# A change to a kernel

A Trainium2 kernel in Tile for eight cores. Each change is traced through the code before it is run; then its result is given, and at the end why.

## The inputs

From the reference program:

~~~python
kernel_name = 'mk_flamingo_gated_d1_seqx_r4_f5d297'
~~~

The reference program's inputs, by name, type and shape, before any split over the cores:

~~~text
x: bfloat16 [4, 512, 512]
ctx_512: bfloat16 [4, 512, 128]
g_xattn: bfloat16 [1]
g_ffn: bfloat16 [1]
L0_xattn_W: bfloat16 [1, 256]
L0_xattn_b: bfloat16 [1]
L0_ffn_w1: bfloat16 [1408, 512]
L0_ffn_w2: bfloat16 [1408, 512]
L0_ffn_w3: bfloat16 [512, 1408]
~~~

## The kernel

This version passes the check below.

~~~python
from concourse import bass, mybir
from concourse.replica_groups import get_cc_xor_peer_info
ACT = mybir.ActivationFunctionType
OP = mybir.AluOpType
AX = mybir.AxisListType
BF = mybir.dt.bfloat16
F32 = mybir.dt.float32
F16 = mybir.dt.float16
I16 = mybir.dt.int16
P = 128
D = 512
H = 1408
NJ = 11
NW = 1408 * 512
MAGIC = 1536.0
def input_shard_spec():
    return {
        "x": (("core_a", "core_b"), "hbm", None),
        "ctx_512": (("core_a", "core_b"), None, None),
        "L0_ffn_w1": (("core_a", "core_b", "hbm"), None),
        "L0_ffn_w2": (("core_a", "core_b", "hbm"), None),
        "L0_ffn_w3": (("core_a", "core_b", "hbm"), None),
    }
def kernel(tc, ins, outs):
    nc = tc.nc
    V, S, G, T, SP = nc.vector, nc.scalar, nc.gpsimd, nc.tensor, nc.sync
    out = outs[0]
    out_rows = out.rearrange("b s d -> (b s) d")
    groups = [list(range(8))]
    cgroups = [(0, 4), (4, 8), (8, 11)]
    from contextlib import ExitStack
    with ExitStack() as es:
        sb = es.enter_context(tc.sbuf_pool(name="sb", bufs=1))
        ps = es.enter_context(tc.psum_pool(name="ps", bufs=1))
        def st(shape, dt, name):
            return sb.tile(shape, dt, name=name)
        def dep(frm, to):
            tc.add_manual_dep(
                frm.ins, to.ins.name,
                mybir.DependencyInfo(mybir.DependencyClass.Sync, mybir.DependencyReason.DATA), reason="order",
            )
        xb = st([P, 2, D], BF, "xb")
        xv = ins["x"][0].rearrange("(t p) d -> p t d", p=P)
        ctxn = st([P, 4, P], BF, "ctxn")
        wn = [st([88, 2, D], BF, f"wn{i}") for i in range(2)]
        w3n = st([64, H], BF, "w3n")
        gsb = st([P, 3], BF, "gsb")
        wcol = st([P, 2], BF, "wcol")
        def bc1(nm):
            return ins[nm].rearrange("(a o) -> a o", a=1).partition_broadcast(P)
        for i in range(2):
            SP.dma_start(out=wn[i][:], in_=ins[f"L0_ffn_w{i + 1}"].rearrange("(a p) d -> p a d", p=88))
        SP.dma_start(out=w3n[:], in_=ins["L0_ffn_w3"][:, :])
        SP.dma_start(out=ctxn[:], in_=ins["ctx_512"][0].rearrange("(p q) c -> p q c", q=4))
        SP.dma_start(out=wcol[:], in_=ins["L0_xattn_W"][0].rearrange("(c p) -> p c", p=P))
        SP.dma_start(out=xb[:, 0, :], in_=xv[:, 0, :])
        SP.dma_start(out=xb[:, 1, :], in_=xv[:, 1, :])
        E_ = mybir.EngineType
        es.enter_context(tc.manual_schedule(engines={E_.PE, E_.DVE, E_.Activation, E_.Pool}))
        onesb = st([P, 512], BF, "onesb")
        V.memset(onesb[:], 1.0)
        idb = st([P, P], BF, "idb")
        G.affine_select(idb[:], onesb[:, 0:P], pattern=[[1, P]], compare_op=OP.is_equal, fill=0.0, base=0, channel_multiplier=-1)
        G.dma_start(out=gsb[:, 1:2], in_=bc1("g_xattn"))
        G.dma_start(out=gsb[:, 0:1], in_=bc1("L0_xattn_b"))
        G.dma_start(out=gsb[:, 2:3], in_=bc1("g_ffn"))
        warm = st([P, 2], F32, "warm")
        S.activation(warm[:, 0:1], onesb[:, 0:1], ACT.Silu)
        ones = st([P, P], F32, "ones")
        V.memset(ones[:], 1.0 / NW)
        nhalf = st([P, 1], F32, "nhalf")
        V.memset(nhalf[:], -0.5)
        nmag = st([P, 1], F32, "nmag")
        V.memset(nmag[:], -MAGIC)
        mag = st([P, 1], F32, "mag")
        V.memset(mag[:], MAGIC)
        idh = st([P, P], F16, "idh")
        wsum = st([P, 6], F32, "wsum")
        V.memset(wsum[:], 0.0)
        part = st([P, 6], F32, "part")
        sm = ps.tile([P, 512], F32, name="sm", tag="sm")
        def warmup(n):
            for i in range(n):
                T.matmul(sm[:, 64:512], onesb[:, 0:P], onesb[:, 0:448], start=True, stop=True)
        every = st([P, 8, 6], F32, "every")
        w1all = [st([P, 8, 4, n], BF, f"w1all{a}") for a, n in enumerate((64, 112))]
        w2all = [st([P, 8, 4, n], BF, f"w2all{a}") for a, n in enumerate((64, 112))]
        w3all = st([P, 8, NJ, 64], BF, "w3all")
        recv = [st([P, 7, n], BF, f"recv{i}") for i, n in enumerate((256, 256, 256, 256))]
        cc = es.enter_context(
            tc.collective(
                replica_groups=groups,
                shared_outs=[every[:], w1all[0][:], w1all[1][:], w2all[0][:], w2all[1][:], w3all[:]] + [r[:] for r in recv],
                sems=10,
            )
        )
        pidG = G.partition_id()
        hm = st([P, 2], F32, "hm")
        G.memset(hm[:], 0.0)
        G.memset(hm[:, bass.ds(pidG % 2, 1)], 1.0)
        c = st([P, 2, D], F32, "c")
        xq = st([P, 2, D], F16, "xq")
        xT = st([P, 2, 4, P], BF, "xT")
        stt = st([P, 2, 6], F32, "stt")
        sx = st([P, 2], F32, "sx")
        nmean = st([P, 1], F32, "nmean")
        mv = st([P, 2, 2], F32, "mv")
        rr = st([P, 2], F32, "rr")
        rr2_ = st([P, 2], F32, "rr2")
        xc = st([P, 2, D], F32, "xc")
        sc_ = st([P, 2, D], F32, "sc_")
        mx = st([P, 2], F32, "mx")
        isx = st([P, 2], F32, "isx")
        ss = st([P, 2], F32, "ss")
        nk = st([P, 2], F32, "nk")
        nm4 = st([P, 2], F32, "nm4")
        nmt = st([P, 2], F32, "nmt")
        junk = st([P, D], F32, "junk")
        s12 = st([P, 2, 2], F32, "s12")
        fl2 = st([P, 2], F32, "fl2")
        kk = st([P, 2], F32, "kk")
        wm = st([P, 3], F32, "wm")
        ws = st([P, 3], F32, "ws")
        tg = st([P, 2], F32, "tg")
        k3 = st([P, 1], F32, "k3")
        k4 = st([P, 1], F32, "k4")
        k3d = st([P, 1], F32, "k3d")
        th = st([P, 2, D], F32, "th")
        thm = st([P, 2], F32, "thm")
        c1k = st([P, 2, D], F32, "c1k")
        wq = [[st([P, 4, n], BF, f"wq{i}{a}") for a, n in enumerate((64, 112))] for i in range(2)]
        w3q = st([P, NJ * 64], BF, "w3q")
        wi = es.enter_context(tc.sbuf_pool(name="wi", bufs=4))
        def c1_(t):
            return slice(t, t + 1)
        def bn(t):
            V.bn_stats(stt[:, t, :], xb[:, t, :])
        def aggr(t):
            c1 = c1_(t)
            V.bn_aggr(mv[:, t, :], stt[:, t, :])
        def aggr2(t):
            c1 = c1_(t)
            if t == 0:
                V.tensor_scalar(rr[:, c1], mv[:, t, 1:2], 1e-5, None, op0=OP.add)
            else:
                G.tensor_scalar(rr[:, c1], sx[:, 1:2], 1.0 / D, 1e-5, op0=OP.mult, op1=OP.add)
            G.tensor_tensor(rr[:, c1], rr[:, c1], nhalf[:], op=OP.pow)
        def sum1():
            S.activation(junk[:], xb[:, 1, :], ACT.Copy, accum_out=sx[:, 0:1])
            G.tensor_scalar(nmean[:], sx[:, 0:1], -1.0 / D, 0.0, op0=OP.mult, op1=OP.add)
            G.tensor_scalar(mv[:, 1, 0:1], sx[:, 0:1], 1.0 / D, 0.0, op0=OP.mult, op1=OP.add)
        def sq1():
            S.activation(junk[:], xb[:, 1, :], ACT.Square, bias=nmean[:], accum_out=sx[:, 1:2])
        def rr2(t):
            c1 = c1_(t)
            (V, G)[t].tensor_scalar(rr2_[:, c1], rr[:, c1], k4[:], 1.0, op0=OP.mult, op1=OP.add)
        def nm4_(t):
            (V, G)[t].tensor_scalar(nm4[:, c1_(t)], mv[:, t, 0:1], k4[:], -1.0, op0=OP.mult, op1=OP.mult)
        def nmt_(t):
            (V, G)[t].tensor_scalar(nmt[:, c1_(t)], thm[:, c1_(t)], k3d[:], mv[:, t, 0:1], op0=OP.mult, op1=OP.subtract)
        def tanh(t):
            S.activation(th[:, t, :], psj[:], ACT.Tanh, bias=sib[:, t : t + 1], scale=0.5, accum_out=thm[:, t : t + 1])
        def shift(t):
            c1 = c1_(t)
            (V, G)[t].tensor_scalar(nk[:, c1], rr[:, c1], nm4[:, c1], nmt[:, c1], op0=OP.mult, op1=OP.add)
        def xcenter(t, a=0, b=D):
            S.activation(xc[:, t, a:b], xb[:, t, a:b], ACT.Identity, scale=rr2_[:, t : t + 1], bias=nk[:, t : t + 1])
        def cadd(t, a=0, b=D):
            V.scalar_tensor_tensor(c[:, t, a:b], th[:, t, a:b], k3[:], xc[:, t, a:b], op0=OP.mult, op1=OP.add)
        def csq(t):
            S.activation(junk[:], c[:, t, :], ACT.Square, accum_out=ss[:, c1_(t)])
        def cmax(t):
            V.tensor_reduce(mx[:, c1_(t)], c[:, t, :], axis=AX.X, op=OP.max, apply_absolute_value=True)
        def xinv(t):
            c1 = c1_(t)
            V.tensor_scalar(mx[:, c1], mx[:, c1], 3.1622777e-11, 1.0 / 127.0, op0=OP.max, op1=OP.mult)
        def xinv2(t):
            c1 = c1_(t)
            V.reciprocal(isx[:, c1], mx[:, c1])
        def xquant(t, a=0, b=D):
            V.tensor_scalar(xq[:, t, a:b], c[:, t, a:b], isx[:, c1_(t)], MAGIC, op0=OP.mult, op1=OP.add)
        def xtrans(t, k0=0, k1=4):
            tp = ps.tile([P, 1024], F16, name="b", tag="b", bufs=7)
            for k in range(k0, k1):
                T.transpose(tp[:, (k - k0) * P : (k - k0 + 1) * P], xq[:, t, k * P : (k + 1) * P], idh[:])
            return tp
        def xevac(t, tp, k0=0, k1=4):
            dst = xT[:, t, k0:k1].rearrange("p k m -> p (k m)")
            V.tensor_scalar(dst, tp[:, 0 : (k1 - k0) * P], MAGIC, None, op0=OP.subtract)
        def xrms(t):
            c1 = c1_(t)
            V.tensor_scalar(ss[:, c1], ss[:, c1], (1.0 + 1e-6) / D, 1e-11, op0=OP.mult, op1=OP.add)
            G.tensor_tensor(ss[:, c1], ss[:, c1], nhalf[:], op=OP.pow)
        def xscales(t):
            c1 = c1_(t)
            V.tensor_scalar(s12[:, t, :], wm[:, 0:2], ss[:, c1], mx[:, c1], op0=OP.mult, op1=OP.mult)
        def xtail():
            for t in range(2):
                V.reciprocal(fl2[:, c1_(t)], s12[:, t, 1:2])
            for t in range(2):
                V.tensor_scalar(amx[:, t, 2:3], fl2[:, c1_(t)], 1e-8, None, op0=OP.mult)
            for t in range(2):
                V.tensor_scalar(kk[:, c1_(t)], nmt[:, c1_(t)], -1.0, k3[:], op0=OP.mult, op1=OP.add)
            for t in range(2):
                V.tensor_scalar(s22[:, c1_(t)], s12[:, t, 1:2], s12[:, t, 1:2], 1.0 / H, op0=OP.mult, op1=OP.mult)
            for t in range(2):
                V.tensor_scalar(ypre[:, c1_(t)], s12[:, t, 1:2], wm[:, 2:3], tg[:, 1:2], op0=OP.mult, op1=OP.mult)
            for t in range(2):
                G.tensor_scalar(c1k[:, t, :], c[:, t, :], kk[:, c1_(t)], 1.0, op0=OP.add, op1=OP.mult)
        gate = st([P, 2, H], F32, "gate")
        av = st([P, 2, H], F32, "av")
        amx = st([P, 2, 5], F32, "amx")
        asq = st([P, 2, 3], F32, "asq")
        junk2 = st([P, 512], F32, "junk2")
        pcs = [(0, 0, 8, 0, 64), (1, 0, 4, 64, 176), (1, 4, 8, 64, 176), (1, 4, 6, 64, 176), (1, 6, 8, 64, 176)]
        def uview(tile_, t, g):
            a, r0, r1, i0, i1 = pcs[g]
            return tile_[:, t, :].rearrange("p (r i) -> p r i", i=176)[:, r0:r1, i0:i1]
        def piece_mm(t, wall, g):
            a, r0, r1, i0, i1 = pcs[g]
            n = (r1 - r0) * (i1 - i0)
            pu = ps.tile([P, 512], F32, name="b", tag="b", bufs=7)
            pv = pu[:, 0:n].rearrange("p (r i) -> p r i", r=r1 - r0)
            for k in range(4):
                T.matmul(pv, xT[:, t, k, :], wall[a][:, r0:r1, k, :], start=(k == 0), stop=(k == 3))
            return pv
        def gmm(t, g):
            pv = piece_mm(t, w1all, g)
            S.activation(uview(gate, t, g), pv, ACT.Silu, scale=s12[:, t, 0:1])
        def umm(t, g, pv=None):
            pv = piece_mm(t, w2all, g) if pv is None else pv
            V.tensor_tensor(uview(av, t, g), pv, uview(gate, t, g), op=OP.mult)
        def umax(t, g):
            m = (0, 1, 3, 3, 4)[g]
            V.tensor_reduce(amx[:, t, m : m + 1], uview(av, t, g), axis=AX.XY, op=OP.max, apply_absolute_value=True)
        def usq(t, g):
            a, r0, r1, i0, i1 = pcs[g]
            jv = junk2[:, 0 : (r1 - r0) * (i1 - i0)].rearrange("p (r i) -> p r i", r=r1 - r0)
            S.activation(jv, uview(av, t, g), ACT.Square, accum_out=asq[:, t, g : g + 1])
        am = st([P, 2], F32, "am")
        ypre = st([P, 2], F32, "ypre")
        s3 = {}
        ia = st([P, 2], F32, "ia")
        sa = st([P, 2], F32, "sa")
        yy = st([P, 2], F32, "yy")
        aq = st([P, 2, H], F16, "aq")
        aT = st([P, 2, NJ, P], BF, "aT")
        ob = st([P, 2, D], BF, "ob")
        s22 = st([P, 2], F32, "s22")
        def mpre(t):
            V.tensor_reduce(am[:, c1_(t)], amx[:, t, 0 : 3 + t], axis=AX.X, op=OP.max)
        def mscale(t):
            c1 = c1_(t)
            V.tensor_scalar(am[:, c1], amx[:, t, 3 + t : 4 + t], am[:, c1], 1.0 / 127.0, op0=OP.max, op1=OP.mult)
            V.reciprocal(ia[:, c1], am[:, c1])
        def bquant(a, b, eng):
            mquant(1, (a, b), eng)
        def mquant(t, gi, eng):
            a, b = gi if isinstance(gi, tuple) else cgroups[gi]
            sl = slice(a * P, b * P)
            if eng is S:
                S.activation(aq[:, t, sl], av[:, t, sl], ACT.Identity, scale=ia[:, c1_(t)], bias=mag[:])
            else:
                eng.tensor_scalar(aq[:, t, sl], av[:, t, sl], ia[:, c1_(t)], MAGIC, op0=OP.mult, op1=OP.add)
        def mtr(t, gi):
            a, b = cgroups[gi]
            tp = ps.tile([P, 1024], F16, name="b", tag="b", bufs=7)
            for j in range(a, b):
                T.transpose(tp[:, (j - a) * P : (j - a + 1) * P], aq[:, t, j * P : (j + 1) * P], idh[:])
            return tp
        def mevac(t, gi, tp, eng):
            a, b = cgroups[gi]
            n = (b - a) * P
            dst = aT[:, t, a:b].rearrange("p j m -> p (j m)")
            if eng is V:
                V.tensor_scalar(dst, tp[:, 0:n], MAGIC, None, op0=OP.subtract)
            else:
                S.activation(dst, tp[:, 0:n], ACT.Identity, bias=nmag[:])
        def mout(t):
            c1 = c1_(t)
            V.tensor_reduce(sa[:, c1], asq[:, t, :], axis=AX.X, op=OP.add)
            V.tensor_scalar(sa[:, c1], sa[:, c1], s22[:, c1], 1e-6, op0=OP.mult, op1=OP.add)
            G.tensor_tensor(sa[:, c1], sa[:, c1], nhalf[:], op=OP.pow)
        def myy(t):
            c1 = c1_(t)
            V.tensor_scalar(yy[:, c1], am[:, c1], ypre[:, c1], sa[:, c1], op0=OP.mult, op1=OP.mult)
        rsplit = {None: (0, 8), 0: (0, 4), 1: (4, 8)}
        def stage3mm(t, gi, h=None):
            rs = slice(*rsplit[h])
            if gi == 0:
                s3[t, h] = ps.tile([P, 512], F32, name="b", tag="b", bufs=7)
            w = 64 * (rs.stop - rs.start)
            a, b = cgroups[gi]
            for j in range(a, b):
                T.matmul(
                    s3[t, h][:, 0:w].rearrange("p (r d) -> p r d", d=64), aT[:, t, j, :], w3all[:, rs, j, :],
                    start=(j == 0), stop=(j == NJ - 1),
                )
        def fin(t, h=None):
            cs = slice(64 * rsplit[h][0], 64 * rsplit[h][1])
            V.scalar_tensor_tensor(
                ob[:, t, cs], s3[t, h][:, 0 : cs.stop - cs.start], yy[:, c1_(t)], c1k[:, t, cs], op0=OP.mult, op1=OP.add
            )
        def gather(i, t, c0, c1):
            rv = recv[i]
            S.dma_start(out=out_rows[t * P : (t + 1) * P, c0:c1], in_=ob[:, t, c0:c1])
            for arm in tc.SwitchCoreId([mybir.EngineType.Pool, mybir.EngineType.SP], n=256):
                me = arm.logical % 8
                if me != 0:
                    peer = get_cc_xor_peer_info(arm.logical, me, node_id_4=arm.node_id_4)
                    cc.remote_dma(
                        rv[:, me - 1, :], ob[:, t, c0:c1], remote_sem=cc.sems[6 + i],
                        pid=peer.peer_pid, routing_id=peer.peer_routing_id, dma_engine_mask=peer.peer_dma_mask,
                    )
                else:
                    cc.wait_entry_barrier(synchronizes=[])
                    total = 0
                    for r in range(1, 8):
                        back = get_cc_xor_peer_info(arm.logical + r, r, node_id_4=arm.node_id_4)
                        total += bin(back.peer_dma_mask).count("1")
                    cc.wait_inc(cc.sems[6 + i], total, acquire=[rv[:]])
                    dst = out_rows.rearrange("(r h p) d -> p r h d", r=8, h=2)
                    SP.dma_start(out=dst[:, 1:8, t, c0:c1], in_=rv[:])
        def tile_tp(dt=BF):
            return ps.tile([P, 1024], dt, name="b", tag="b", bufs=7)
        def w12_tr(i):
            tp = tile_tp()
            for a in range(2):
                for k in range(4):
                    o = k * 176 + a * 88
                    T.transpose(tp[:, o : o + 88], wn[i][:, a, k * P : (k + 1) * P], idb[0:88, 0:88])
            return tp
        wps = [None, None]
        qa = {}
        def wq1(i, a, eng=V):
            i0, i1 = ((0, 64), (64, 176))[a]
            n = i1 - i0
            q = wi.tile([P, 1024], I16, name="q", tag="q")
            qa[i, a] = q[:, 0 : 4 * n].rearrange("p (k i) -> p k i", k=4)
            src = wps[i][:, 0:704].rearrange("p (k i) -> p k i", k=4)[:, :, i0:i1]
            if eng is V:
                V.tensor_scalar(qa[i, a], src, ws[:, i : i + 1], None, op0=OP.mult)
            else:
                S.activation(qa[i, a], src, ACT.Copy, scale=ws[:, i : i + 1])
        def wq2(i, a, eng=V):
            eng.tensor_scalar(wq[i][a][:], qa[i, a], 1.0, -1.0, op0=OP.min, op1=OP.max)
        def wsend(i, a):
            dst = (w1all, w2all)[i][a]
            sem = cc.sems[1 + 2 * i + a]
            n = cc.remote_dma_broadcast_einops(
                dst[:].rearrange("p r k i -> p r (k i)"), wq[i][a][:].rearrange("p k i -> p (k i)"), remote_sem=sem,
                repeat="R p f -> S p R f",
            )
            cc.wait_inc(sem, n, acquire=[dst[:]])
        wjunk = st([P, 1024], BF, "wjunk")
        warmup(8)
        for i in range(2):
            S.activation(wjunk[0:88, 0:512], wn[i][:, 0, :], ACT.Abs, accum_out=wsum[0:88, 2 * i : 2 * i + 1])
            V.tensor_reduce(wsum[0:88, 2 * i + 1 : 2 * i + 2], wn[i][:, 1, :], axis=AX.X, op=OP.add, apply_absolute_value=True)
        S.activation(wjunk[0:64, 0:704], w3n[:, 0:704], ACT.Abs, accum_out=wsum[0:64, 4:5])
        V.tensor_reduce(wsum[0:64, 5:6], w3n[:, 704:1408], axis=AX.X, op=OP.add, apply_absolute_value=True)
        wjb = st([P, P], BF, "wjb")
        wcm = st([P, 2], BF, "wcm")
        G.tensor_scalar(wjb[:], onesb[:, 0:P], wcol[:, 1:2], 0.0, op0=OP.mult, op1=OP.add)
        G.tensor_scalar(wcm[:], hm[:], wcol[:, 0:1], 0.0, op0=OP.mult, op1=OP.add)
        ct = tile_tp()
        for q in range(4):
            T.transpose(ct[:, q * P : (q + 1) * P], ctxn[:, q, :], idb[:])
        T.matmul(sm[:, 0:6], ones[:], wsum[:], start=True, stop=True)
        V.tensor_copy(part[:], sm[:, 0:6])
        inc = cc.remote_dma_broadcast_einops(every[:], part[:], remote_sem=cc.sems[0], repeat="R p f -> S p R f")
        cc.wait_inc(cc.sems[0], inc, acquire=[every[:]])
        ctT = st([P, 4 * P], BF, "ctT")
        S.activation(
            ctT[:].rearrange("p (m q) -> p q m", q=4), ct[:, 0 : 4 * P].rearrange("p (q m) -> p q m", q=4), ACT.Copy
        )
        S.activation(tg[:, 0:1], gsb[:, 1:2], ACT.Tanh)
        sum1()
        sib = st([P, 2], F32, "sib")
        for t in range(2):
            for h in range(2):
                T.matmul(
                    sm[:, 8 + t : 9 + t], ctT[:, (2 * h + t) * P : (2 * h + t + 1) * P], wcm[:, h : h + 1],
                    start=(h == 0), stop=(h == 1),
                )
        psj = ps.tile([P, 512], F32, name="b", tag="b", bufs=7)
        T.matmul(psj[:], wjb[:], ctT[:], start=True, stop=True)
        wps[0] = w12_tr(0)
        wps[1] = w12_tr(1)
        bn(0)
        V.tensor_scalar(sib[:], sm[:, 8:10], gsb[:, 0:1], 0.5, op0=OP.add, op1=OP.mult)
        aggr(0)
        V.tensor_scalar(k4[:], tg[:, 0:1], 0.4, None, op0=OP.mult)
        V.tensor_scalar(k3d[:], tg[:, 0:1], -0.3 / D, None, op0=OP.mult)
        aggr2(0)
        nm4_(0)
        V.tensor_scalar(k3[:], tg[:, 0:1], 0.3, None, op0=OP.mult)
        V.tensor_copy(idh[:], idb[:])
        tanh(0)
        sq1()
        V.tensor_reduce(wm[:], every[:].rearrange("p r (f e) -> p f r e", e=2), axis=AX.XY, op=OP.add)
        nmt_(0)
        rr2(0)
        V.tensor_scalar(wm[:], wm[:], 1e-5, None, op0=OP.max)
        shift(0)
        V.reciprocal(ws[:], wm[:])
        aggr2(1)
        wq1(0, 0)
        wq2(0, 0)
        wsend(0, 0)
        rr2(1)
        nm4_(1)
        xcenter(0, 0, 256)
        xcenter(0, 256, 512)
        t3 = tile_tp()
        for j in range(NJ):
            T.transpose(t3[:, j * 64 : (j + 1) * 64], w3n[:, j * P : (j + 1) * P], idb[0:64, 0:64])
        wq1(1, 0, S)
        tanh(1)
        cadd(0, 0, 256)
        cadd(0, 256, 512)
        csq(0)
        wq1(0, 1, S)
        wq2(1, 0)
        wsend(1, 0)
        nmt_(1)
        shift(1)
        cmax(0)
        xinv(0)
        xinv2(0)
        xcenter(1)
        wq1(1, 1, S)
        warmup(15)
        xquant(0, 0, 256)
        txa = xtrans(0, 0, 2)
        xquant(0, 256, 512)
        txb = xtrans(0, 2, 4)
        wq2(0, 1)
        wsend(0, 1)
        warmup(2)
        xevac(0, txa, 0, 2)
        xevac(0, txb, 2, 4)
        xrms(0)
        cadd(1)
        xscales(0)
        cmax(1)
        csq(1)
        gmm(0, 0)
        xinv(1)
        wq2(1, 1)
        wsend(1, 1)
        xinv2(1)
        xrms(1)
        w3i = wi.tile([P, 1024], I16, name="q", tag="q")
        S.activation(w3i[:, 0 : NJ * 64], t3[:, 0 : NJ * 64], ACT.Copy, scale=ws[:, 2:3])
        xquant(1)
        tx1 = xtrans(1)
        u00 = piece_mm(0, w2all, 0)
        xevac(1, tx1)
        xscales(1)
        V.tensor_scalar(w3q[:], w3i[:, 0 : NJ * 64], 1.0, -1.0, op0=OP.min, op1=OP.max)
        i3 = cc.remote_dma_broadcast_einops(
            w3all[:].rearrange("p r j d -> p r (j d)"), w3q[:], remote_sem=cc.sems[5], repeat="R p f -> S p R f"
        )
        cc.wait_inc(cc.sems[5], i3, acquire=[w3all[:]])
        umm(0, 0, u00)
        gmm(1, 0)
        umax(0, 0)
        S.activation(tg[:, 1:2], gsb[:, 2:3], ACT.Tanh)
        usq(0, 0)
        xtail()
        umm(1, 0)
        umax(1, 0)
        gmm(0, 1)
        gmm(0, 2)
        usq(1, 0)
        umm(0, 1)
        umax(0, 1)
        umm(0, 2)
        mpre(0)
        umax(0, 2)
        usq(0, 1)
        usq(0, 2)
        gmm(1, 1)
        mscale(0)
        mquant(0, 0, V)
        mquant(0, 1, S)
        mquant(0, 2, G)
        mout(0)
        gmm(1, 2)
        umm(1, 1)
        umax(1, 1)
        umm(1, 3)
        ta = [mtr(0, 0), mtr(0, 1)]
        umm(1, 4)
        ta.append(mtr(0, 2))
        for gi in range(3):
            mevac(0, gi, ta[gi], S)
        umax(1, 3)
        umax(1, 4)
        mpre(1)
        mscale(1)
        usq(1, 1)
        myy(0)
        for gi in range(3):
            stage3mm(0, gi, 0)
        bquant(0, 5, V)
        bquant(5, 8, S)
        usq(1, 2)
        bquant(8, 11, G)
        fin(0, 0)
        gather(0, 0, 0, 256)
        stage3mm(0, 0, 1)
        stage3mm(0, 1, 1)
        tb = [mtr(1, gi) for gi in range(3)]
        mevac(1, 0, tb[0], V)
        mevac(1, 1, tb[1], S)
        stage3mm(0, 2, 1)
        mevac(1, 2, tb[2], V)
        mout(1)
        fin(0, 1)
        gather(1, 0, 256, 512)
        myy(1)
        for gi in range(3):
            stage3mm(1, gi, 0)
        for gi in range(3):
            stage3mm(1, gi, 1)
        fin(1, 0)
        gather(2, 1, 0, 256)
        fin(1, 1)
        gather(3, 1, 256, 512)
~~~

## The check

Each version is built for the chip and then run in the instruction-level simulator with its race detector on. The run must end, and the outputs must be finite and agree with the reference within bounds. A version can fail by a data race, a semaphore race, a deadlock, NaN or inf, wrong values, a read of memory that it has not written, or a refusal by the build. The simulator fills memory that was never written with NaN and refuses most reads of bytes that still belong to an earlier tile. Tile gives a tile its slot at its first write; tiles of one tag take their slots in the order in which the code first writes them, while other ready work may be reordered; a deadlock over slots is found when the kernel is built. The race detector takes semaphore waits and drains, with what follows from them, as order. Queue order serves between TensorE's matmuls and transposes, except in the row-tile case below; on another engine it does not order a compute instruction's write after an earlier compute instruction's read, whatever the distance. It also counts as data races, when nothing orders them, two engines on one PSUM bank and 32-partition quadrant, reads included; two matmuls from different row tiles of one tiling mode into one bank and quadrant; and two Pool instructions in which different Q7 cores both read or both write the same 16 partitions, the cores being counted from each operand's start partition. A wait on an engine's compute instruction covers its earlier compute instructions. Most reads of SBUF or PSUM bytes last written under another tensor's name are refused, padding included.

## Change 1, to the kernel above

~~~diff
--- before.py
+++ after.py
@@ -184,8 +184,11 @@
             for k in range(k0, k1):
                 T.transpose(tp[:, (k - k0) * P : (k - k0 + 1) * P], xq[:, t, k * P : (k + 1) * P], idh[:])
             return tp
-        def xevac(t, tp, k0=0, k1=4):
+        def xevac(t, tp, k0=0, k1=4, eng=V):
             dst = xT[:, t, k0:k1].rearrange("p k m -> p (k m)")
+            if eng is S:
+                S.activation(dst, tp[:, 0 : (k1 - k0) * P], ACT.Identity, bias=nmag[:])
+                return
             V.tensor_scalar(dst, tp[:, 0 : (k1 - k0) * P], MAGIC, None, op0=OP.subtract)
         def xrms(t):
             c1 = c1_(t)
@@ -216,12 +219,14 @@
         def uview(tile_, t, g):
             a, r0, r1, i0, i1 = pcs[g]
             return tile_[:, t, :].rearrange("p (r i) -> p r i", i=176)[:, r0:r1, i0:i1]
-        def piece_mm(t, wall, g):
+        def piece_mm(t, wall, g, mid=None):
             a, r0, r1, i0, i1 = pcs[g]
             n = (r1 - r0) * (i1 - i0)
             pu = ps.tile([P, 512], F32, name="b", tag="b", bufs=7)
             pv = pu[:, 0:n].rearrange("p (r i) -> p r i", r=r1 - r0)
             for k in range(4):
+                if k == 3 and mid is not None:
+                    mid()
                 T.matmul(pv, xT[:, t, k, :], wall[a][:, r0:r1, k, :], start=(k == 0), stop=(k == 3))
             return pv
         def gmm(t, g):
@@ -284,7 +289,7 @@
         def myy(t):
             c1 = c1_(t)
             V.tensor_scalar(yy[:, c1], am[:, c1], ypre[:, c1], sa[:, c1], op0=OP.mult, op1=OP.mult)
-        rsplit = {None: (0, 8), 0: (0, 4), 1: (4, 8)}
+        rsplit = {None: (0, 8), 0: (0, 4), 1: (4, 8), 2: (4, 6), 3: (6, 8)}
         def stage3mm(t, gi, h=None):
             rs = slice(*rsplit[h])
             if gi == 0:
@@ -415,21 +420,20 @@
         t3 = tile_tp()
         for j in range(NJ):
             T.transpose(t3[:, j * 64 : (j + 1) * 64], w3n[:, j * P : (j + 1) * P], idb[0:64, 0:64])
+        tanh(1)
         wq1(1, 0, S)
-        tanh(1)
         cadd(0, 0, 256)
         cadd(0, 256, 512)
-        csq(0)
         wq1(0, 1, S)
-        wq2(1, 0)
-        wsend(1, 0)
         nmt_(1)
         shift(1)
         cmax(0)
+        wq2(1, 0)
+        wsend(1, 0)
         xinv(0)
         xinv2(0)
         xcenter(1)
-        wq1(1, 1, S)
+        csq(0)
         warmup(15)
         xquant(0, 0, 256)
         txa = xtrans(0, 0, 2)
@@ -439,24 +443,30 @@
         wsend(0, 1)
         warmup(2)
         xevac(0, txa, 0, 2)
-        xevac(0, txb, 2, 4)
+        xevac(0, txb, 2, 4, S)
+        wq1(1, 1, S)
+        cadd(1)
+        cmax(1)
         xrms(0)
-        cadd(1)
-        xscales(0)
-        cmax(1)
         csq(1)
-        gmm(0, 0)
         xinv(1)
         wq2(1, 1)
         wsend(1, 1)
         xinv2(1)
-        xrms(1)
+        xscales(0)
+        gmm(0, 0)
         w3i = wi.tile([P, 1024], I16, name="q", tag="q")
         S.activation(w3i[:, 0 : NJ * 64], t3[:, 0 : NJ * 64], ACT.Copy, scale=ws[:, 2:3])
-        xquant(1)
-        tx1 = xtrans(1)
-        u00 = piece_mm(0, w2all, 0)
-        xevac(1, tx1)
+        txs = []
+        def tx1a():
+            xquant(1, 0, 256)
+            txs.append(xtrans(1, 0, 2))
+        u00 = piece_mm(0, w2all, 0, tx1a)
+        xquant(1, 256, 512)
+        txs.append(xtrans(1, 2, 4))
+        xrms(1)
+        xevac(1, txs[0], 0, 2)
+        xevac(1, txs[1], 2, 4)
         xscales(1)
         V.tensor_scalar(w3q[:], w3i[:, 0 : NJ * 64], 1.0, -1.0, op0=OP.min, op1=OP.max)
         i3 = cc.remote_dma_broadcast_einops(
@@ -523,9 +533,11 @@
         myy(1)
         for gi in range(3):
             stage3mm(1, gi, 0)
-        for gi in range(3):
-            stage3mm(1, gi, 1)
+        for h in (2, 3):
+            for gi in range(3):
+                stage3mm(1, gi, h)
         fin(1, 0)
         gather(2, 1, 0, 256)
-        fin(1, 1)
+        fin(1, 2)
+        fin(1, 3)
         gather(3, 1, 256, 512)
~~~

### Trace

1. The diff, in order.
- `xevac` gains `eng`. With S it runs an Identity activation with `bias=nmag[:]`, from a tag "b" PSUM tile into `xT`.
- `piece_mm` gains `mid`, called before the k=3 matmul.
- `rsplit` gains 2: (4, 6) and 3: (6, 8).
- `tanh(1)` moves ahead of `wq1(1, 0, S)`. `csq(0)`, `wq2(1, 0)`, `wsend(1, 0)` and `wq1(1, 1, S)` move later.
- `xevac(0, txb, 2, 4, S)` replaces the V form. `xrms(0)` moves behind `cmax(1)`; `xscales(0)` and `gmm(0, 0)` move behind `xinv2(1)`.
- `xquant(1)`, `xtrans(1)` and `xevac(1)` are split into halves. The first half's quantise and transposes go inside u00. `xrms(1)` moves down.
- The second half of the last stage becomes two tiles, `s3[1,2]` and `s3[1,3]`, with fins 2 and 3.

2. The new evacuation. `S.activation(dst, tp[:, 0:256], ACT.Identity, bias=nmag[:])` reads fp16 from PSUM, which ScalarE may read at any dtype, and writes bf16 to SBUF. `nmag` is filled early by `V.memset(nmag[:], -MAGIC)`. The values are 1536 plus an integer within ±127, where fp16 steps by 1; subtracting 1536 in fp32 is exact, and bf16 holds integers to 256. Can V on `txa` and S on `txb` collide? Each is a [P,1024] F16 tile of 2048 bytes, one bank of its own. The Trainium skill's PSUM page makes a collision a matter of one bank and quadrant, so two banks are clean. The destinations `xT[:, 0, 0:2]` and `xT[:, 0, 2:4]` are disjoint.

3. Is the open group in u00 damaged by the transposes in its middle? Matmuls k=0,1,2 write `pv` in u00's bank; then `xtrans(1, 0, 2)` writes a fresh "b" tile; then k=3 runs with start=False. The Trainium skill's PSUM page says a 2-byte transpose clears the bits of its own bank. u00 is still live, since `umm(0, 0, u00)` reads it later, so the fresh tile sits in another bank. The partial sum survives. Each transpose writes 128 contiguous fp16 elements, an even aligned run.

4. Slots of tag "b", bufs=7, by first write: ct 1, psj 2, wps0 3, wps1 4, t3 5, txa 6, txb 7, gmm(0,0) 8, u00 9, txs[0] 10, txs[1] 11, gmm(1,0) 12, umm(1,0) 13.
- 8 needs one release: ct, read last by the `ctT` activation.
- 9: psj, read last by `tanh(1)`, now earlier.
- 10: wps0, read last by `wq1(0, 1, S)`.
- 11 needs one more: `txb`, read last by `xevac(0, txb, 2, 4, S)`, is free before wps1, read last by `wq1(1, 1, S)`. That moved behind `xevac(0, txb, 2, 4, S)`, still ahead of u00 on the ScalarE queue.
- 12: another of `txa`, `txb` and wps1, since t3's last reader is the `w3i` activation, written before u00 but behind theirs. 13: the last of those three.

Every releasing reader stands earlier in the code than the tile that needs the slot, so no cycle arises. With `sm` the pool uses 8 banks.

5. Can `tx1a` make PE wait for something behind itself? Its transposes need `xquant(1, 0, 256)`, which needs `c[:,1]` from `cadd(1)` and `isx[:,1]` from `xinv2(1)`. Those run through `cmax(1)` and `xinv(1)` on V, all ahead of it; none reads u00. V's next instruction is `xquant(1, 256, 512)`, also independent of u00. `xevac(1, txs[0], 0, 2)` waits only for the transposes. No loop.

6. Moved reads on the small columns.
- `xrms(0)` reads `ss[:,0]`: written by `csq(0)`, which now follows `xcenter(1)`, still earlier.
- `xscales(0)` reads `ss[:,0]`, `mx[:,0]` and `wm`: after `xrms(0)` and `xinv(0)`.
- `gmm(0, 0)` reads `s12[:, 0, 0:1]`: `xscales(0)` is on the line above.
- `xrms(1)` reads `ss[:,1]`: `csq(1)` is earlier. `xscales(1)` follows `xrms(1)` and `xinv(1)`; `xtail` is later.
- `nmt_(1)` and `shift(1)` come after `tanh(1)`. `xcenter(1)` needs `nk[:,1]`, already produced. `cadd(1)` needs `xc[:,1]` and `th[:,1]`, both produced.
- `junk` is written by ScalarE activations alone and nobody reads it.

7. Tag "q", bufs=4: first writes (0,0), (1,0), (0,1), (1,1), then `w3i`. The order of the first four is unchanged, and `w3i` takes the slot freed by `wq2(0, 0)`, long past. `wq2(1, 0)` and `wq2(1, 1)` still follow their `wq1`.

8. Collectives. Sends go (0,0), (1,0), (0,1), (1,1), w3, with semaphores 1, 3, 2, 4, 5: the same sequence on every core, with no send dropped and one `wait_inc` each. Does a Pool wait now stand before something its own send requires? `wsend(1, 0)` now stands behind the Pool ops `nmt_(1)` and `shift(1)`, which need only `tanh(1)` and `rr`, both independent of that send. `xrms(0)`'s Pool pow stood behind `wsend(0, 1)` before and still does; `wsend(1, 1)` needs `wq2(1, 1)`, which on V stands behind `cadd(1)`, `cmax(1)`, the V half of `xrms(0)` and `xinv(1)`, none needing a later receive. Which engine holds the library's waits is not printed, but no added dependency runs backward.

9. The tail. For h=2, `w` = 64·2 = 128, `rs` = 4:6, and the rhs `w3all[:, 4:6, j, :]` gives 2×64 against an output of [P,2,64]. j runs 0..3, 4..7, 8..10; start holds at j=0 and stop at j=10. h=3 uses 6:8 into its own tile. `fin(1, 2)` writes `ob[:, 1, 256:384]` and `fin(1, 3)` writes 384:512, together covering `gather(3, 1, 256, 512)`. That gather follows both fins, so its DMA reads depend on both. Live at that point: three s3 tiles and at most a few with readers earlier in the code, under 7. A fin on V reads its own bank while PE writes another.

10. Weighing. Nothing found reads early, shares a bank or waits backward; the arithmetic is unchanged. The riskiest new access is the transposes inside u00's open accumulation, closed by `tp = ps.tile([P, 1024], F16, name="b", tag="b", bufs=7)`, a separate bank while u00 is live. The forecast is a pass, with a small remainder for slot or collective behaviour not printed.

Verdict before the run: it passes the check (chance of passing: 88 in 100).

### Result

The version passed the check.

## Why change 1 passed

A near version read memory that it had not written, or went out of bounds:

~~~text
concourse.bass_interp.WorkerFailure: Worker process crashed during simulation: 4 (exit code 1), 5 (exit code 1), 6 (exit code 1), 8 (exit code 1)
Worker 4 raised RuntimeError: Attempt to read data for sbuf tensor s12_174 (id: 51) accessed memory that's uninitialized
(The other workers' errors are in this exception's `raised`, and on stderr.)
~~~

From that version to this one:

~~~diff
--- before.py
+++ after.py
@@ -450,5 +450,4 @@
         xrms(0)
         csq(1)
-        gmm(0, 0)
         xinv(1)
         wq2(1, 1)
@@ -456,4 +455,5 @@
         xinv2(1)
         xscales(0)
+        gmm(0, 0)
         w3i = wi.tile([P, 1024], I16, name="q", tag="q")
         S.activation(w3i[:, 0 : NJ * 64], t3[:, 0 : NJ * 64], ACT.Copy, scale=ws[:, 2:3])
~~~

The weakest place is the moved pair `xscales(0)` and `gmm(0, 0)`. `gmm(0, 0)` passes `scale=s12[:, t, 0:1]` with t=0 to its Silu activation. The only writer of that column is `V.tensor_scalar(s12[:, t, :], wm[:, 0:2], ss[:, c1], mx[:, c1], op0=OP.mult, op1=OP.mult)` in `xscales(0)`. Tile derives a read's dependence from writes earlier in the code, so the reading line must come after the writing line.

The near version kept `gmm(0, 0)` directly after `csq(1)`, ahead of `xscales(0)`. No write of `s12` stood before that read, so nothing held the activation. Worker 4 reported a read of `s12_174` that was "uninitialized". That read is this activation's scale: the two printed hunks only move `gmm(0, 0)`, and every other reader of `s12` stands after the `xscales` call that writes its columns. In the passing version `xscales(0)` stands on the line just above it. The rule comes from the code's order together with the message.

The rest also holds. The halves of `xquant(1)` need only `cadd(1)` and `xinv2(1)`, both earlier. The transposes inside u00 write their own bank of tag "b". The last half-stage fills `ob[:, 1, 256:384]` and `ob[:, 1, 384:512]` before `gather(3, 1, 256, 512)`.

On a chip. No chip run of this version is shown, and a pass in the simulator leaves that open.

The trace in hindsight. The forecast was right. Step 6 decided it: it names `s12[:, 0, 0:1]` as the operand and finds `xscales(0)` on the line above `gmm(0, 0)`, the line the near version lacked.

Step 4 is false in "still ahead of u00 on the ScalarE queue": u00's matmuls run on TensorE; nothing of `piece_mm` is on ScalarE. Step 8 is false in "which need only `tanh(1)` and `rr`": `nmt_(1)` and `shift(1)` also read `k3d`, `mv` and `nm4`, all written earlier.

Step 8 left the library's waits open as unprinted; `cc.wait_inc` itself holds no engine by default. The slot counts of step 4 and the semaphores 1, 3, 2, 4, 5 recount correctly. The pass settles the slot doubt of step 10, which the build decides, and the collective doubt for the simulator only.

To carry over. When a change delays the line that computes a scale column, check every call that takes that column as `scale=` or a pointer scalar and confirm it still stands after the writer in the code, since Tile derives a read's dependence on a write from writes earlier in the code.
